# A change to a kernel

A Trainium2 kernel in Tile for eight cores. Each change is traced through the code before it is run; then its result is given, and at the end why.

## The inputs

From the reference program:

~~~python
kernel_name = 'mk_seq_postln_d1_jaxref_r4_6ea376'
~~~

The reference program's inputs, by name, type and shape, before any split over the cores:

~~~text
L0_attn_x: bfloat16 [1, 4096, 256]
L0_attn_Wqkv_w: bfloat16 [256, 256]
L0_attn_Wqkv_b: bfloat16 [256]
L0_attn_U: bfloat16 [16, 32]
L0_attn_Wo_w: bfloat16 [256, 256]
L0_ffn_w1_w: bfloat16 [1024, 256]
L0_ffn_w1_s: bfloat16 [1024]
L0_ffn_w2_w: bfloat16 [1024, 256]
L0_ffn_w2_s: bfloat16 [1024]
L0_ffn_h1_w: bfloat16 [1024, 1024]
L0_ffn_h1_s: bfloat16 [1024]
L0_ffn_h2_w: bfloat16 [1024, 1024]
L0_ffn_h2_s: bfloat16 [1024]
L0_ffn_w3_w: bfloat16 [256, 1024]
L0_ffn_w3_s: bfloat16 [256]
~~~

## The kernel

This version passes the check below. Parts that the changes do not touch are left out, as marked.

~~~python
from contextlib import ExitStack
import numpy as np
import concourse.bass as bass
from concourse import mybir
from concourse.kernels.custom_comms.mesh import tile_mesh_allgather_device, tile_mesh_alltoall_device
F32 = mybir.dt.float32
BF16 = mybir.dt.bfloat16
F32R = mybir.dt.float32r
I32 = mybir.dt.int32
ALU = mybir.AluOpType
ACTF = mybir.ActivationFunctionType
AX = mybir.AxisListType
ET = mybir.EngineType
GROUPS = [list(range(8))]
MAGIC = 12582912.0
SHIFT = 60.0
SCORE_BOUND = 136.0
MEAN_BOUND = 16.0
def input_shard_spec():
    c = ("core_a", "core_b", "hbm")
    return {
        "L0_attn_x": (None, c, None),
# ... lines 23 to 32 left out
def _tables():
    half = 8
    inv = (np.float32(1.0) / np.power(np.float32(10000.0), np.arange(half, dtype=np.float32) / np.float32(half))).astype(np.float32)
    ang = (np.arange(4096, dtype=np.float32)[:, None] * inv[None, :]).astype(np.float32)
    c, s = np.cos(ang.astype(np.float64)), np.sin(ang.astype(np.float64))
    rope = np.concatenate([c, s, -s, c], axis=1).astype(np.float32)
    p = np.arange(128)
    cp = np.zeros((128, 425), np.float32)
    cp[:, :128] = np.eye(128)
    for h in range(2):
        for s4 in range(4):
            cp[:, 128 + h * 4 + s4] = (p // 16) == (2 * s4 + h)
    cp[:, 136] = np.where(p % 32 == 16, -4.0 * SHIFT, 0.0)
    for g in range(4):
        for i in range(32):
            cp[32 * g + i, 137 + i] = 1.0
    cp[:, 169:297] = (p[:, None] // 16) == (p[None, :] // 16)
    cp[:, 297:425] = np.where(p % 32 == 16, -1.0, 0.0)[None, :]
    return rope, cp
def kernel(tc, ins, outs):
    nc = tc.nc
    V, G, S, PE = nc.vector, nc.gpsimd, nc.scalar, nc.tensor
    cols = [0.0]
    class T:
        @staticmethod
        def matmul(out, lhsT, rhs, **kw):
            cols[0] += float(np.prod(rhs.shape)) / 128.0
            return PE.matmul(out, lhsT=lhsT, rhs=rhs, **kw)
        @staticmethod
        def transpose(out, in_, identity):
            cols[0] += float(np.prod(in_.shape)) / 128.0
            return PE.transpose(out, in_, identity)
    rope_np, cp_np = _tables()
    rope_d = nc.inline_tensor(rope_np, name="rope_tab")
    cp_d = nc.inline_tensor(cp_np, name="const_pack")
    pid = nc.sync.partition_id()
# ... lines 69 to 71 left out
    C = es.enter_context(tc.sbuf_pool(name="const", bufs=1))
    PP = es.enter_context(tc.sbuf_pool(name="pw", bufs=4))
    AW = es.enter_context(tc.sbuf_pool(name="aw", bufs=2))
    def ctile(shape, dt, name):
        return C.tile(shape, dt, name=name, tag=name)
    x_sb = ctile([128, 4, 256], BF16, "x_sb")
    wq_sb = ctile([128, 2, 256], BF16, "wq_sb")
    wo_sb = ctile([128, 2, 256], BF16, "wo_sb")
    cp = ctile([128, cp_np.shape[1]], F32, "cp")
    bias_bc = ctile([128, 256], BF16, "bias_bc")
    u_sb = ctile([16, 32], BF16, "u_sb")
    ropeq = ctile([128, 4, 32], F32, "ropeq")
    raw_stack = ExitStack()
    RW = raw_stack.enter_context(tc.sbuf_pool(name="raw", bufs=1))
    es.callback(raw_stack.close)
    pre_stack = ExitStack()
    W = pre_stack.enter_context(tc.sbuf_pool(name="prew", bufs=2))
    ropek = W.tile([128, 2, 16, 32], F32, name="ropek", tag="ropek", bufs=1)
# ... lines 90 to 94 left out
    nc.sync.dma_start(out=x_sb[:, 1:4, :], in_=xr[:, 1:4, :])
    nc.sync.dma_start(out=ropeq[:], in_=rope_d[bass.ds(pid * 512, 512), :].rearrange("(t p) f -> p t f", p=128))
    nc.sync.dma_start(out=bias_bc[:], in_=ins["L0_attn_Wqkv_b"][:].partition_broadcast(128))
    nc.sync.dma_start(out=ropek[:], in_=rope_d[:, :].rearrange("(a p j) f -> p a j f", p=128, j=16))
    nc.sync.dma_start(out=wo_sb[:], in_=ins["L0_attn_Wo_w"][:, :].rearrange("(a p) f -> p a f", p=128))
    identf = cp[:, 0:128]
    shiftv = cp[:, 136:137]
# ... lines 102 to 112 left out
    KT = ctile([128, 4, 4, 128], F32R, "KT")
    vpad = ctile([128, 4, 16, 32], BF16, "vpad")
    GM = ctile([128, 8, 128], F32R, "GM")
    GB = ctile([128, 128], F32R, "GB")
    qsend0 = W.tile([128, 8, 32], F32R, name="qsend0", tag="qsend0", bufs=1)
    qrecv0 = W.tile([128, 8, 32], F32R, name="qrecv0", tag="qrecv0", bufs=1)
    qsend1 = W.tile([128, 8, 96], F32R, name="qsend1", tag="qsend1", bufs=1)
    qrecv1 = W.tile([128, 8, 96], F32R, name="qrecv1", tag="qrecv1", bufs=1)
    kpad = W.tile([128, 4, 16, 32], F32R, name="kpad", tag="kpad", bufs=1)
    ma = ctile([128, 4], F32, "ma")
    nq2 = ctile([128, 4, 2, 8], F32, "nq2")
    wqT = ctile([128, 2, 256], BF16, "wqT")
    woT = ctile([128, 2, 256], BF16, "woT")
    alq = ctile([128, 256], F32, "alq")
    alo = ctile([128, 256], F32, "alo")
    flag_i = ctile([1, 1], I32, "flag_i")
    wall = ctile([128, 8, 22, 128], BF16, "wall")
    x2 = ctile([128, 4, 256], F32, "x2")
    xT = ctile([128, 2, 512], BF16, "xT")
    ysend = [C.tile([128, 8, 32], F32, name=f"ysend{t}", tag="ysend", bufs=2) for t in range(4)]
    yrecv = [C.tile([128, 8, 32], F32, name=f"yrecv{t}", tag="yrecv", bufs=2) for t in range(4)]
    G.memset(kpad[:].bitcast(F32), 0.0)
    G.memset(vpad[:], 0.0)
    onek = cp[:, 0:64]
    G.memset(vpad[:, :, :, 16:17], 1.0)
    G.tensor_copy(kpad[:, :, :, 16:17], ones_f[:, 0:64].rearrange("p (a b c) -> p a b c", a=4, b=16))
    tern = {}
    def tern_a(w_sb, ps, tag, nm):
        rs = W.tile([128, 2], F32, name=f"rs{nm}", tag="t_rs")
        V.tensor_reduce(out=rs[:], in_=w_sb[:], axis=AX.X, op=ALU.add, apply_absolute_value=True)
        pt = ps.tile([128, 2], F32, name=f"tp{nm}", tag=tag)
        T.matmul(pt[:, 0:2], lhsT=ones_f[:], rhs=rs[:], start=True, stop=True)
        thr = W.tile([128, 2], F32, name=f"thr{nm}", tag="t_thr")
        V.tensor_reduce(out=thr[:, 0:1], in_=pt[:, 0:2], axis=AX.X, op=ALU.add)
        V.tensor_scalar(out=thr[:, 1:2], in0=thr[:, 0:1], scalar1=-0.05 / 65536.0, scalar2=None, op0=ALU.mult)
        V.tensor_scalar(out=thr[:, 0:1], in0=thr[:, 0:1], scalar1=0.05 / 65536.0, scalar2=None, op0=ALU.mult)
        tern[nm] = (rs, thr)
    def tern_b(w_sb, nm):
        rs, thr = tern[nm]
        le = W.tile([128, 512], BF16, name=f"le{nm}", tag="t_le", bufs=1)
        sg = W.tile([128, 2, 256], BF16, name=f"sg{nm}", tag="t_sg", bufs=1)
        wf = w_sb[:].rearrange("p a f -> p (a f)")
        V.tensor_scalar(out=le[:], in0=wf, scalar1=thr[:, 1:2], scalar2=None, op0=ALU.is_le)
        V.scalar_tensor_tensor(out=sg[:].rearrange("p a f -> p (a f)"), in0=wf, scalar=thr[:, 0:1], in1=le[:], op0=ALU.is_ge, op1=ALU.subtract)
        tern[nm] = (rs, sg)
    def tern_c(wT, ps, tag, nm, evac):
        rs, sg = tern[nm]
        pt2 = ps.tile([128, 2, 256], BF16, name=f"tq{nm}", tag=tag)
        for ic in range(2):
            for a in range(2):
                T.transpose(pt2[:, ic, a * 128 : (a + 1) * 128], sg[:, a, ic * 128 : (ic + 1) * 128], ident[:])
        if evac == "act":
            S.activation(wT[:], pt2[:], ACTF.Copy)
        else:
            V.tensor_copy(wT[:], pt2[:])
    def tern_d(al, ps, tag, nm, evac):
        rs = tern[nm][0]
        dg = W.tile([128, 2, 128], F32, name=f"dg{nm}", tag="t_dg", bufs=1)
        for a in range(2):
            G.tensor_scalar(out=dg[:, a, :], in0=identf, scalar1=rs[:, a : a + 1], scalar2=None, op0=ALU.mult)
        pa = ps.tile([128, 256], F32, name=f"ta{nm}", tag=tag)
        T.matmul(pa[:], lhsT=ones_f[:], rhs=dg[:].rearrange("p a f -> p (a f)"), start=True, stop=True)
        if evac == "act":
            S.activation(al[:], pa[:], ACTF.Copy, scale=1.0 / (256.0 * 7.0))
        else:
            V.tensor_scalar(out=al[:], in0=pa[:], scalar1=1.0 / (256.0 * 7.0), scalar2=None, op0=ALU.mult)
    proj_of = {}
    qi_of = {}
    qiT_of = {}
    def rt_q1(t):
        src = x_sb[:, t, :]
        V.tensor_reduce(out=ma[:, t : t + 1], in_=src, axis=AX.X, op=ALU.max, apply_absolute_value=True)
        V.tensor_scalar(out=ma[:, t : t + 1], in0=ma[:, t : t + 1], scalar1=1e-6, scalar2=None, op0=ALU.max)
        rc = W.tile([128, 2], F32, name=f"rc{t}", tag="rc")
        V.reciprocal(rc[:, 0:1], ma[:, t : t + 1])
        V.tensor_scalar(out=rc[:, 1:2], in0=rc[:, 0:1], scalar1=-1.0, scalar2=None, op0=ALU.mult)
        qi = W.tile([128, 256], BF16, name=f"qi{t}", tag="qi")
        V.tensor_scalar(out=qi[:], in0=src, scalar1=rc[:, 0:1], scalar2=1.0, op0=ALU.mult, op1=ALU.min)
        qi_of[t] = (qi, rc)
    def rt_q2(t):
        qi, rc = qi_of[t]
        A = W.tile([128, 256], F32, name=f"qa{t}", tag="qa", bufs=1)
        V.scalar_tensor_tensor(out=A[:], in0=qi[:], scalar=ma[:, t : t + 1], in1=x_sb[:, t, :], op0=ALU.mult, op1=ALU.subtract)
        V.scalar_tensor_tensor(out=A[:], in0=A[:], scalar=rc[:, 1:2], in1=qi[:], op0=ALU.mult, op1=ALU.add)
        V.tensor_scalar(out=A[:], in0=A[:], scalar1=7.0, scalar2=MAGIC, op0=ALU.mult, op1=ALU.add)
        V.tensor_scalar(out=qi[:], in0=A[:], scalar1=MAGIC, scalar2=-8.0, op0=ALU.subtract, op1=ALU.max)
    def rt_T(t, ps, tag, evac):
        qi, _ = qi_of[t]
        qiT = W.tile([128, 2, 128], BF16, name=f"qiT{t}", tag="qiT")
        pt = ps.tile([128, 2, 128], BF16, name=f"xt{t}", tag=tag)
        for ic in range(2):
            T.transpose(pt[:, ic, :], qi[:, ic * 128 : (ic + 1) * 128], ident[:])
        if evac == "act":
            S.activation(qiT[:], pt[:], ACTF.Copy)
        else:
            V.tensor_copy(qiT[:], pt[:])
        qiT_of[t] = qiT
    def rt_P(t, ps, tag):
        qiT = qiT_of[t]
        pp = ps.tile([128, 256], F32, name=f"pj{t}", tag=tag)
        for ic in range(2):
            T.matmul(pp[:], lhsT=qiT[:, ic, :], rhs=wqT[:, ic, :], start=(ic == 0), stop=(ic == 1))
        proj = W.tile([128, 256], F32, name=f"proj{t}", tag="proj")
        V.scalar_tensor_tensor(out=proj[:], in0=pp[:], scalar=ma[:, t : t + 1], in1=alq[:], op0=ALU.mult, op1=ALU.mult)
        V.tensor_tensor(out=proj[:], in0=proj[:], in1=bias_bc[:], op=ALU.add)
        proj_of[t] = proj
    def rot(eng, proj, A_of, out, tg, t):
        pv = proj[:].rearrange("p (h i e) -> p h i e", h=16, e=2)
        qa = W.tile([128, 16, 2, 8], F32, name=f"{tg}a{t}", tag=f"{tg}a", bufs=1)
        qb = W.tile([128, 16, 2, 8], F32, name=f"{tg}b{t}", tag=f"{tg}b", bufs=1)
        eng.tensor_tensor(out=qa[:], in0=pv[:, :, :, 0].unsqueeze(2).to_broadcast([128, 16, 2, 8]), in1=A_of(0), op=ALU.mult)
        eng.tensor_tensor(out=qb[:], in0=pv[:, :, :, 1].unsqueeze(2).to_broadcast([128, 16, 2, 8]), in1=A_of(1), op=ALU.mult)
        out(qa, qb)
    def rt_rotq(t):
        dst = qsend0[:] if t == 0 else qsend1[:, :, (t - 1) * 32 : t * 32]
        def fin(qa, qb):
            V.tensor_tensor(out=dst, in0=qa[:].rearrange("p (c h) e i -> p c (h e i)", h=2), in1=qb[:].rearrange("p (c h) e i -> p c (h e i)", h=2), op=ALU.add)
        rot(V, proj_of[t], lambda k: ropeq[:, t, 16 * k : 16 * k + 16].rearrange("p (e i) -> p e i", e=2).unsqueeze(1).to_broadcast([128, 16, 2, 8]), fin, "rq", t)
    def rt_rotk(t, eng=G):
        def fin(qa, qb):
            eng.tensor_tensor(out=kpad[:, t, :, 0:16].rearrange("p j (e i) -> p j e i", e=2), in0=qa[:], in1=qb[:], op=ALU.add)
        rot(eng, proj_of[t], lambda k: ropek[:, t % 2, :, 16 * k : 16 * k + 16].rearrange("p j (e i) -> p j e i", e=2), fin, "rk", t)
    def rt_v(t, eng):
        src = proj_of[t][:].rearrange("p (j d) -> p j d", j=16)
        if eng == "act":
            S.activation(vpad[:, t, :, 0:16], src, ACTF.Copy)
        else:
            V.tensor_copy(vpad[:, t, :, 0:16], src)
    def rt_KT(t, jqs, ps, tag, evac):
        n = len(jqs)
        pk = ps.tile([128, n, 128], F32R, name=f"kt{t}{jqs[0]}", tag=tag)
        for i, jq in enumerate(jqs):
            T.transpose(pk[:, i, :], kpad[:, t, jq * 4 : jq * 4 + 4, :].rearrange("p j d -> p (j d)"), identr[:])
        dst = KT[:, t, jqs[0] : jqs[0] + n, :]
        if evac == "act":
            S.activation(dst, pk[:].bitcast(F32), ACTF.Copy)
        else:
            V.tensor_copy(dst, pk[:])
    qs_of = {}
    def q_T(t, ps, tag):
        if t == 0:
            src = qrecv0[:].rearrange("p s f -> p (s f)")
        else:
            qr2 = W.tile([128, 8, 32], F32R, name=f"qr2{t}", tag="qr2", bufs=3)
            G.tensor_copy(qr2[:], qrecv1[:, :, (t - 1) * 32 : t * 32])
            src = qr2[:].rearrange("p s f -> p (s f)")
        return src
    def q_T2(t, src, ps, tag):
        pt = ps.tile([128, 2, 128], F32R, name=f"qt{t}", tag=tag)
        for b in range(2):
            T.transpose(pt[:, b, :], src[:, b * 128 : b * 128 + 128], identr[:])
        qs = AW.tile([128, 2, 128], F32R, name=f"qs{t}", tag="qs")
        V.tensor_copy(qs[:], pt[:])
        qs_of[t] = qs
    def q_M(t, h, sp, ps, tag, evac):
        qs = qs_of[t]
        pq = ps.tile([128, 2, 2, 128], F32, name=f"pq{t}{h}{sp}", tag=tag)
        for i in range(2):
            T.matmul(pq[:, i, :, :].rearrange("p b n -> p (b n)"), lhsT=GM[:, h * 4 + sp * 2 + i, :], rhs=qs[:].rearrange("p b n -> p (b n)"), start=True, stop=True)
        dst = qT[:, h, t, :, sp * 256 : sp * 256 + 256].rearrange("p b (s n) -> p s b n", s=2)
        if evac == "act":
            S.activation(dst, pq[:], ACTF.Identity, bias=shiftv)
        else:
            V.tensor_scalar(out=dst, in0=pq[:], scalar1=shiftv, scalar2=None, op0=ALU.add)
    def q_N(t, ps, tag):
        qs = qs_of[t]
        pn = ps.tile([128, 2, 128], F32, name=f"pn{t}", tag=tag)
        for b in range(2):
            T.matmul(pn[:, b, :], lhsT=qs[:, b, :], rhs=GB[:], start=True, stop=True)
        cpy = W.tile([128, 256], F32, name=f"nc{t}", tag="ncp", bufs=1)
        V.tensor_copy(cpy[:], pn[:].rearrange("p b n -> p (b n)"))
        V.tensor_tensor(out=cpy[:], in0=cpy[:], in1=cpy[:], op=ALU.mult)
        V.tensor_reduce(out=nq2[:, t, :, :], in_=cpy[:].rearrange("p (b g d) -> p b g d", b=2, g=8), axis=AX.X, op=ALU.add)
    with tc.psum_pool(name="pre", bufs=8) as PS:
        tern_a(wq_sb, PS, "pp", "q")
        rt_q1(0)
        tern_b(wq_sb, "q")
        tern_c(wqT, PS, "pp", "q", "act")
        rt_q2(0)
        tern_d(alq, PS, "pp", "q", "act")
        rt_T(0, PS, "pp", "act")
        rt_P(0, PS, "pp")
        rt_rotq(0)
        tile_mesh_alltoall_device(tc, qrecv0[:], qsend0[:], replica_groups=GROUPS)
        pu = PS.tile([32, 16], BF16, name="pu", tag="pp")
        T.transpose(pu[:], u_sb[:], ident[0:16, 0:16])
        uT = W.tile([32, 8, 16], BF16, name="uT", tag="uT", bufs=1)
        V.tensor_copy(uT[:], pu[:].unsqueeze(1).to_broadcast([32, 8, 16]))
        uT4 = W.tile([32, 4, 32], BF16, name="uT4", tag="uT4", bufs=1)
        G.memset(uT4[:], 0.0)
        V.tensor_copy(uT4[:, :, 0:16], uT[:, 0:4, :])
        uTf = uT[:].rearrange("p c d -> p (c d)")
        pg = PS.tile([128, 2, 128], F32, name="pg", tag="pp")
        T.matmul(pg[:, 0, :], lhsT=uTf, rhs=uT4[:].rearrange("p c d -> p (c d)"), start=True, stop=True)
        T.matmul(pg[:, 1, :], lhsT=uTf, rhs=uTf, start=True, stop=True)
        for i in range(4):
            S.activation(GM[:, i, :], pg[:, 0, :], ACTF.Copy, scale=cp[:, 128 + i : 129 + i])
        rt_rotk(0, V)
        rt_v(0, "act")
        rt_KT(0, (0, 1, 2, 3), PS, "pp", "act")
        src0 = q_T(0, PS, "pp")
        q_T2(0, src0, PS, "pp")
        for sp in range(2):
            q_M(0, 0, sp, PS, "pp", "act" if sp == 0 else "dve")
        for i in range(4, 8):
            S.activation(GM[:, i, :], pg[:, 0, :], ACTF.Copy, scale=cp[:, 128 + i : 129 + i])
        V.tensor_tensor(out=GB[:], in0=pg[:, 1, :], in1=cp[:, 169:297], op=ALU.mult)
        rt_q1(1)
        rt_q2(1)
        rt_T(1, PS, "pp", "dve")
        rt_P(1, PS, "pp")
        rt_rotk(1)
        rt_v(1, "dve")
    w1_sb = RW.tile([128, 256], BF16, name="w1_sb", tag="w1")
    w2_sb = RW.tile([128, 256], BF16, name="w2_sb", tag="w2")
    h1_sb = RW.tile([128, 1024], BF16, name="h1_sb", tag="h1")
    h2_sb = RW.tile([128, 1024], BF16, name="h2_sb", tag="h2")
    w3_sb = RW.tile([128, 2, 128], BF16, name="w3_sb", tag="w3")
    wpack = RW.tile([128, 22, 128], BF16, name="wpack", tag="wpack")
    for dst, nm in ((w1_sb, "L0_ffn_w1_w"), (w2_sb, "L0_ffn_w2_w"), (h1_sb, "L0_ffn_h1_w"), (h2_sb, "L0_ffn_h2_w")):
        nc.sync.dma_start(out=dst[:], in_=ins[nm][:, :])
    s_bc = RW.tile([128, 6, 128], BF16, name="s_bc", tag="s_bc")
    for i, nm in enumerate(("L0_ffn_w1_s", "L0_ffn_w2_s", "L0_ffn_h1_s", "L0_ffn_h2_s")):
        nc.sync.dma_start(out=s_bc[:, i, :], in_=ins[nm][:].partition_broadcast(128))
    nc.sync.dma_start(out=s_bc[:, 4:6, :].rearrange("p a n -> p (a n)"), in_=ins["L0_ffn_w3_s"][:].partition_broadcast(128))
    nc.sync.dma_start(out=w3_sb[:], in_=ins["L0_ffn_w3_w"][:, :].rearrange("(a p) f -> p a f", p=128))
    ps_stack = ExitStack()
    PSS = ps_stack.enter_context(tc.psum_pool(name="ps_s", bufs=2, reuse_waits="tile"))
    PSX = ps_stack.enter_context(tc.psum_pool(name="ps_x", bufs=2, reuse_waits="tile"))
    man = tc.manual_schedule(engines={ET.PE, ET.DVE, ET.Activation})
    man.__enter__()
    BGP = {"ps": PSX, "tag": "x"}
    def bt(shape, dt, nm):
        return BGP["ps"].tile(shape, dt, name=nm, tag=BGP["tag"])
    done = set()
    def PEW(delay=1, span=1):
        return ("pe", delay, span, None)
    def PEC():
        return ("cont", 1, 1, None)
    def DV(delay=1):
        return ("dv", delay, 1, None)
    def WAITFOR(key, delay=0):
        return ("wait", delay, 1, key)
    def co_rt(t):
        yield DV()
        rt_q1(t)
        yield DV()
        rt_q2(t)
        yield PEW(1)
        rt_T(t, PSX, "x", "dve")
        yield PEW()
        rt_P(t, PSX, "x")
        yield DV()
        rt_rotk(t)
        rt_rotq(t)
        yield DV()
        rt_v(t, "dve")
        done.add(f"rot{t}")
        yield PEW(3)
        rt_KT(t, (0, 1), PSX, "x", "dve")
        yield PEW()
        rt_KT(t, (2, 3), PSX, "x", "dve")
        done.add(f"kt{t}")
    def co_rt1():
        yield PEW()
        rt_KT(1, (0, 1), PSX, "x", "dve")
        yield PEW()
        rt_KT(1, (2, 3), PSX, "x", "dve")
        yield DV(1)
        rt_rotq(1)
        done.add("rot1")
    def co_wo():
        yield PEW(6)
        tern_a(wo_sb, PSX, "x", "o")
        yield DV(1)
        tern_b(wo_sb, "o")
        yield PEW(1)
        tern_c(woT, PSX, "x", "o", "dve")
        yield PEW(1)
        tern_d(alo, PSX, "x", "o", "dve")
        done.add("wo")
    def co_q():
        for sp in range(2):
            yield PEW()
            q_M(0, 1, sp, PSX, "x", "dve")
        yield PEW()
        q_N(0, PSX, "x")
        for t in range(1, 4):
            yield WAITFOR(f"rot{t}")
        yield DV()
        tile_mesh_alltoall_device(tc, qrecv1[:], qsend1[:], replica_groups=GROUPS)
        done.add("qx")
        srcs = [None] * 4
        yield DV(3)
        for t in range(1, 4):
            srcs[t] = q_T(t, PSX, "x")
        for t in range(1, 4):
            yield PEW(2 if t == 1 else 1)
            q_T2(t, srcs[t], PSX, "x")
            for h in range(2):
                for sp in range(2):
                    yield PEW()
                    q_M(t, h, sp, PSX, "x", "dve")
            yield PEW()
            q_N(t, PSX, "x")
        done.add("q")
    def co_flag():
        for t in range(2, 4):
            yield WAITFOR(f"kt{t}")
        yield DV()
        sqt = W.tile([128, 2, 16, 32], F32, name="ksq", tag="ropek", bufs=1)
        sq = sqt[:].rearrange("p a j f -> p (a j f)").rearrange("p (t j d) -> p t j d", t=4, j=16)
        kv = kpad[:].bitcast(F32)[:, :, :, 0:16]
        G.tensor_tensor(out=sq, in0=kv, in1=kv, op=ALU.mult)
        ksum = W.tile([128, 4, 16], F32, name="ksum", tag="ksum", bufs=1)
        V.tensor_reduce(out=ksum[:], in_=kv.rearrange("p t j d -> p t d j"), axis=AX.X, op=ALU.add)
        yield DV(3)
        nk2 = W.tile([128, 4, 16], F32, name="nk2", tag="nk2", bufs=1)
        V.tensor_reduce(out=nk2[:], in_=sq, axis=AX.X, op=ALU.add)
        yield WAITFOR("q")
        yield DV()
        red = W.tile([128, 4], F32, name="red", tag="red", bufs=1)
        V.tensor_reduce(out=red[:, 0:2], in_=nq2[:].rearrange("p t b (s h) -> p h (t b s)", h=2), axis=AX.X, op=ALU.max)
        V.tensor_reduce(out=red[:, 2:4], in_=nk2[:].rearrange("p (h a) j -> p h (a j)", h=2), axis=AX.X, op=ALU.max)
        yield PEW()
        pr = bt([128, 256], F32, "pr")
        T.transpose(pr[0:4, 0:128], red[:], identf)
        T.matmul(pr[0:1, 128:192], lhsT=ones_f[:, 0:1], rhs=ksum[:].rearrange("p t d -> p (t d)"), start=True, stop=True)
        col = W.tile([4, 1], F32, name="col", tag="col", bufs=1)
        V.tensor_reduce(out=col[:], in_=pr[0:4, 0:128], axis=AX.X, op=ALU.max)
        kb = W.tile([1, 64], F32, name="kb", tag="kb", bufs=1)
        V.tensor_copy(kb[:], pr[0:1, 128:192])
        kv4 = kb[:].rearrange("p (h a d) -> p h a d", h=2, a=2)
        kb1 = W.tile([1, 2, 16], F32, name="kb1", tag="kb1", bufs=1)
        V.tensor_tensor(out=kb1[:], in0=kv4[:, :, 0, :], in1=kv4[:, :, 1, :], op=ALU.add)
        V.tensor_tensor(out=kb1[:], in0=kb1[:], in1=kb1[:], op=ALU.mult)
        yield PEW()
        pr2 = bt([1, 4], F32, "pr2")
        T.matmul(pr2[:], lhsT=col[:], rhs=identf[0:4, 0:4], start=True, stop=True)
        mm = W.tile([1, 4], F32, name="mm", tag="mm", bufs=1)
        V.tensor_copy(mm[:], pr2[:])
        kb2 = W.tile([1, 2], F32, name="kb2", tag="kb2", bufs=1)
        V.tensor_reduce(out=kb2[:], in_=kb1[:], axis=AX.X, op=ALU.add)
        u = W.tile([1, 2, 2], F32, name="uu", tag="uu", bufs=1)
        V.tensor_tensor(out=u[:, 0, :], in0=mm[:, 0:2], in1=mm[:, 2:4], op=ALU.mult)
        V.tensor_tensor(out=u[:, 1, :], in0=mm[:, 0:2], in1=kb2[:], op=ALU.mult)
        V.tensor_scalar(out=u[:, 0, :], in0=u[:, 0, :], scalar1=float((4.0 * SCORE_BOUND) ** 2), scalar2=None, op0=ALU.is_le)
        V.tensor_scalar(out=u[:, 1, :], in0=u[:, 1, :], scalar1=float((4.0 * MEAN_BOUND * 4096.0) ** 2), scalar2=None, op0=ALU.is_le)
        okf = W.tile([1, 1], F32, name="okf", tag="okf", bufs=1)
        V.tensor_reduce(out=okf[:], in_=u[:].rearrange("p a b -> p (a b)"), axis=AX.X, op=ALU.min)
        V.tensor_copy(flag_i[:], okf[:])
        done.add("flag")
    def co_wt():
        jobs = []
        for i, (src, nb) in enumerate(((w1_sb, 2), (w2_sb, 2), (h1_sb, 8), (h2_sb, 8))):
            for f0 in range(0, nb, 4):
                jobs.append(([src[:, f * 128 : (f + 1) * 128] for f in range(f0, min(f0 + 4, nb))], i))
        jobs.append(([w3_sb[:, a, :] for a in range(2)], 4))
        i0 = 0
        for j, (blks, si) in enumerate(jobs):
            n = len(blks)
            yield PEW(8 if j == 0 else 1)
            pt = bt([128, 4, 128], F32, f"wt{j}")
            for i in range(n):
                T.matmul(pt[:, i, :], lhsT=blks[i], rhs=ident[:], start=True, stop=True)
            sc_b = s_bc[:, 4:6, :] if si == 4 else s_bc[:, si : si + 1, :].to_broadcast([128, n, 128])
            if si == 0:
                V.scalar_tensor_tensor(out=wpack[:, i0 : i0 + n, :], in0=pt[:, 0:n, :], scalar=0.5, in1=sc_b, op0=ALU.mult, op1=ALU.mult)
            else:
                V.tensor_tensor(out=wpack[:, i0 : i0 + n, :], in0=pt[:, 0:n, :], in1=sc_b, op=ALU.mult)
            i0 += n
        yield WAITFOR("qx")
        yield DV(5)
        tile_mesh_allgather_device(tc, wall[:].rearrange("p r k n -> p r (k n)"), wpack[:].rearrange("p k n -> p (k n)"), "R p f -> S p R f", replica_groups=GROUPS)
        done.add("wt")
    fw = {}
    def co_fin(t, h, b, sb):
        yield PEW(2)
        fin = bt([128, 4, 32], F32, f"fi{t}{h}{b}")
        for s4 in range(4):
            T.matmul(fin[:, s4, :], lhsT=sb[:, s4 * 128 : (s4 + 1) * 128], rhs=selr[:], start=True, stop=True)
        rec = AW.tile([128, 4], F32, name=f"re{t}{h}{b}", tag="re")
# ... lines 495 to 508 left out
    def ln_stats(src, nm):
        st = AW.tile([128, 6], F32, name=f"st{nm}", tag="ln_st")
        mv = AW.tile([128, 2], F32, name=f"mv{nm}", tag="ln_mv")
        V.bn_stats(out=st[:], in_=src)
        V.bn_aggr(out=mv[:], in_=st[:])
        ve = AW.tile([128, 1], F32, name=f"ve{nm}", tag="ln_ve")
        G.tensor_scalar(out=ve[:], in0=mv[:, 1:2], scalar1=1e-5, scalar2=None, op0=ALU.add)
        rs = AW.tile([128, 1], F32, name=f"rsd{nm}", tag="ln_rs")
        G.tensor_tensor(out=rs[:], in0=ve[:], in1=nhalf[:, 0:1], op=ALU.pow)
        return mv, rs
    def ln_apply(out, src, mv, rs):
        V.tensor_scalar(out=out, in0=src, scalar1=mv[:, 0:1], scalar2=rs[:], op0=ALU.subtract, op1=ALU.mult)
    def co_post(t):
# ... lines 522 to 524 left out
        ym = AW.tile([128, 2], F32, name=f"ym{t}", tag="ym")
        V.tensor_reduce(out=ym[:, 0:1], in_=y, axis=AX.X, op=ALU.max, apply_absolute_value=True)
        V.tensor_scalar(out=ym[:, 0:1], in0=ym[:, 0:1], scalar1=1e-6, scalar2=None, op0=ALU.max)
        V.reciprocal(ym[:, 1:2], ym[:, 0:1])
        yield DV()
        A = AW.tile([128, 256], F32, name=f"yA{t}", tag="yA", bufs=1)
        yi = AW.tile([128, 256], BF16, name=f"yi{t}", tag="yi", bufs=1)
        V.tensor_scalar(out=A[:], in0=y, scalar1=ym[:, 1:2], scalar2=1.0, op0=ALU.mult, op1=ALU.min)
        V.tensor_scalar(out=A[:], in0=A[:], scalar1=7.0, scalar2=MAGIC, op0=ALU.mult, op1=ALU.add)
        V.tensor_scalar(out=yi[:], in0=A[:], scalar1=MAGIC, scalar2=-8.0, op0=ALU.subtract, op1=ALU.max)
# ... lines 535 to 538 left out
        yT = AW.tile([128, 2, 128], BF16, name=f"yT{t}", tag="yT", bufs=1)
# ... lines 540 to 544 left out
        r = AW.tile([128, 256], F32, name=f"r{t}", tag="res")
        V.scalar_tensor_tensor(out=r[:], in0=po[:], scalar=ym[:, 0:1], in1=alo[:], op0=ALU.mult, op1=ALU.mult)
        yield DV()
        V.tensor_tensor(out=r[:], in0=r[:], in1=x_sb[:, t, :], op=ALU.add)
        mv, rs = ln_stats(r[:], f"a{t}")
        yield DV(2)
        ln_apply(x2[:, t, :], r[:], mv, rs)
        x2b = AW.tile([128, 256], BF16, name=f"x2b{t}", tag="x2b", bufs=1)
# ... lines 553 to 559 left out
    def ftile(shape, dt, nm, tag, bufs=1):
        return fw["p"].tile(shape, dt, name=nm, tag=tag, bufs=bufs)
    def w_of(kind, m, k):
        return wall[:, m, {"w1": 0, "w2": 2, "h1": 4, "h2": 12}[kind] + k, :]
    def fillers(columns):
        n = int(columns // 512)
        if n > 0 and not ("tail" in done):
            pd = bt([128, 512], F32, f"fl{len(fill_names)}")
            fill_names.append(0)
            for _ in range(n):
                PE.matmul(pd[:], lhsT=ident[:], rhs=wqT[:].rearrange("p a f -> p (a f)"), start=True, stop=True)
    fill_names = []
    ff = {}
    def ff_tiles(nm, N):
        ff[nm] = tuple(ftile([128, 8, N], dt, f"{k}{nm}", f"{k}{N}") for k, dt in (("u", F32), ("th", BF16), ("hA", BF16), ("wv", BF16))) + (N,)
# ... lines 575 to 600 left out
        nm = f"b{ts[0]}"
# ... lines 602 to 617 left out
    def h_layer(nm, li):
        u, th, hA, _, N = ff[nm]
        src, kind = ((hA, "h1"), (th, "h2"))[li]
        for m in range(8):
            yield PEW(1, 2 if N == 256 else 1)
            p = bt([128, N], F32, f"h{nm}{li}{m}")
            for kk in range(8):
                if kk == 4 and N == 256:
                    yield PEC()
                T.matmul(p[:], lhsT=w_of(kind, m, kk), rhs=src[:, kk, :], start=(kk == 0), stop=(kk == 7))
            V.tensor_copy(u[:, m, :], p[:])
    def gelu_of(nm, li):
        u, th, hA, _, N = ff[nm]
        S.activation((th if li == 0 else hA)[:], u[:], ACTF.Gelu)
        done.add(f"{nm}g{li + 1}")
# ... lines 633 to 646 left out
    def co_out(t, src, i):
# ... lines 648 to 653 left out
        r = AW.tile([128, 256], F32, name=f"r2{t}", tag="res")
        V.tensor_tensor(out=r[:], in0=po[:], in1=x2[:, t, :], op=ALU.add)
        yield DV()
        mv, rs = ln_stats(r[:], f"b{t}")
# ... lines 658 to 662 left out
        ov = out_d[0, :, :].rearrange("(r t p) f -> p r t f", r=8, p=128)
        nq = 4 if t == 3 else 1
        for q in range(nq):
            w = 8 // nq
            eng = nc.sync if q % 2 == 0 else nc.scalar
            if t != 3:
                eng = nc.sync
            eng.dma_start(out=ov[:, q * w : (q + 1) * w, t, :], in_=obr[:, q * w : (q + 1) * w, :])
    def co_tail3():
        yield WAITFOR("post3")
# ... lines 673 to 678 left out
        for m0 in range(0, 8, 2):
# ... lines 680 to 685 left out
            ms = slice(m0, m0 + 2)
            S.activation(th[:, ms, :], p[:, :, 0, :], ACTF.Tanh)
            V.tensor_copy(u[:, ms, :], p[:, :, 0, :])
            V.tensor_tensor(out=wv[:, ms, :], in0=p[:, :, 1, :], in1=u[:, ms, :], op=ALU.mult)
            V.scalar_tensor_tensor(out=hA[:, ms, :], in0=th[:, ms, :], scalar=1.0, in1=wv[:, ms, :], op0=ALU.add, op1=ALU.mult)
        src, dst = hA, hB
        for li, kind in enumerate(("h1", "h2")):
            for m0 in range(0, 8, 2):
                p = bt([128, 2, N], F32, f"h3{li}{m0}")
                for i in range(2):
                    for kk in range(8):
                        T.matmul(p[:, i, :], lhsT=w_of(kind, m0 + i, kk), rhs=src[:, kk, :], start=(kk == 0), stop=(kk == 7))
                S.activation(dst[:, m0 : m0 + 2, :], p[:], ACTF.Gelu)
            src, dst = dst, src
        yield from co_out(t, src, 0)
    active = []
    def spawn(gen, n, front=False):
        e = {"g": gen, "r": None, "t": 0}
        advance(e, n)
        if e["g"] is not None:
            if front:
                active.insert(0, e)
            else:
                active.append(e)
    def advance(e, n):
        try:
            kind, delay, span, key = next(e["g"])
            e["r"] = (kind, n + delay, span, key)
        except StopIteration:
            e["g"] = None
    def settle(e, n):
        while e["g"] is not None and e["r"][0] == "wait" and e["r"][3] in done:
            advance(e, n)
    block_ends = set()
    def run_step(n, pe_ok):
        pe, dv = 1, 1
        for e in list(active):
            if e["g"] is not None and e["r"][0] == "cont":
                advance(e, n)
                pe -= 1
        for e in list(active):
            settle(e, n)
            if e["g"] is None:
                continue
            kind, ready, span, key = e["r"]
            if ready > n:
                continue
            if kind == "pe" and pe > 0 and not any((n + i) in block_ends for i in range(span)):
                advance(e, n)
                pe -= 1
            elif kind == "dv" and dv > 0:
                advance(e, n)
                dv -= 1
            settle(e, n)
        active[:] = [e for e in active if e["g"] is not None]
    def drain(n):
        while active:
            progress = False
            for e in list(active):
                if e["g"] is None:
                    continue
                settle(e, n)
                if e["g"] is not None and e["r"][0] != "wait":
                    advance(e, n)
                    progress = True
                settle(e, n)
            active[:] = [e for e in active if e["g"] is not None]
            if not progress:
                break
    def s_mm(dst, t, h, b, kt):
        rtl, jq, g = kt // 16, (kt // 4) % 4, kt % 4
        PE.matmul(dst, lhsT=KT[32 * g : 32 * g + 32, 2 * h + rtl, jq, :], rhs=qT[32 * g : 32 * g + 32, h, t, b, :], start=True, stop=True)
    def pv_mm(a, h, kt, p):
        g = kt % 4
        PE.matmul(a[32 * g : 32 * g + 32, :], lhsT=vpad[:, 2 * h + kt // 16, kt % 16, :], rhs=p, start=(kt < 4), stop=(kt >= 28))
    sb0 = {}
    def true_max_path(psA, psB, acc):
        M = AW.tile([128, 64], F32, name="rowmax", tag="sl_m", bufs=1)
        pm = AW.tile([128, 4], F32, name="partmax", tag="sl_p", bufs=1)
        E = AW.tile([64, 128], F32, name="pick", tag="sl_e", bufs=1)
        MT = AW.tile([64, 128], F32, name="maxT", tag="sl_mt", bufs=1)
        qf = qT[:].rearrange("p h t b n -> p (h t b n)")
        kf = KT[:].rearrange("p r a n -> p (r a n)")
        tmp = AW.tile([128, 128], F32R, name="sl_tmp", tag="sl_tmp", bufs=1)
        vtmp = AW.tile([128, 128], BF16, name="sl_vtmp", tag="sl_vtmp", bufs=1)
        for h in range(2):
            with tc.For_i(0, 32, 1) as i:
                V.tensor_copy(tmp[:], qf[:, bass.ds(i * 128 + h * 4096, 128)])
                for part in range(2):
                    dst = psA if part == 0 else psB
                    js = range(3) if part == 0 else range(3)
                    for k in js:
                        j = part * 3 + k
                        g, rtl = j % 4, j // 4
                        PE.matmul(dst[:, k, :], lhsT=tmp[32 * g : 32 * g + 32, :], rhs=KT[32 * g : 32 * g + 32, 2 * h + rtl, :, :].rearrange("p a n -> p (a n)"), start=True, stop=True)
                    V.tensor_reduce(out=pm[:, part : part + 1], in_=dst[:].rearrange("p a n -> p (a n)"), axis=AX.X, op=ALU.max)
                for k in range(2):
                    j = 6 + k
                    g, rtl = j % 4, j // 4
                    PE.matmul(psA[:, k, :], lhsT=tmp[32 * g : 32 * g + 32, :], rhs=KT[32 * g : 32 * g + 32, 2 * h + rtl, :, :].rearrange("p a n -> p (a n)"), start=True, stop=True)
                V.tensor_reduce(out=pm[:, 2:3], in_=psA[:, 0:2, :].rearrange("p a n -> p (a n)"), axis=AX.X, op=ALU.max)
                V.tensor_reduce(out=M[:, bass.ds(i + h * 32, 1)], in_=pm[:, 0:3], axis=AX.X, op=ALU.max)
        PE.transpose(psA[0:64, 0, 0:128], M[:], identf)
        V.tensor_copy(MT[:], psA[0:64, 0, 0:128])
        with tc.For_i(0, 64, 1) as i:
# ... lines 791 to 794 left out
        p = PP.tile([128, 3, 512], BF16, name="rp", tag="p")
        vf = vpad[:].rearrange("p r j d -> p (r j d)")
        for h in range(2):
            for b in range(2):
                V.memset(sb0[(h, b)][:].bitcast(F32), 0.0)
                with tc.For_i(0, 8, 1) as i:
                    V.tensor_copy(tmp[:], kf[:, bass.ds(i * 128 + h * 1024, 128)])
                    V.tensor_copy(vtmp[:], vf[:, bass.ds(i * 128 + h * 1024, 128)])
                    for half in range(2):
                        for k in range(2):
                            g = half * 2 + k
                            PE.matmul(psA[:, k, :], lhsT=tmp[32 * g : 32 * g + 32, :], rhs=qT[32 * g : 32 * g + 32, h, 0, b, :], start=True, stop=True)
                        S.activation(p[:, 0:2, :], psA[:, 0:2, :], ACTF.Exp, scale=0.25)
                        for k in range(2):
                            g = half * 2 + k
                            PE.matmul(psB[32 * g : 32 * g + 32, 0, :], lhsT=vtmp[:, g * 32 : g * 32 + 32], rhs=p[:, k, :], start=True, stop=True)
                    V.tensor_tensor(out=sb0[(h, b)][:], in0=psB[:, 0, :], in1=sb0[(h, b)][:].bitcast(F32), op=ALU.add)
        for n, ps in ((n_first, psA), (n_first + 1, psB)):
            for i, (t, h, b, kt) in enumerate(groups[n]):
                s_mm(ps[:, i, :], t, h, b, kt)
    groups = []
    for part in ((0,), (1, 2, 3)):
# ... lines 817 to 819 left out
    NG = len(groups)
# ... lines 821 to 827 left out
    def emit_S(n, fill=True):
        ps = PSS.tile([128, 3, 512], F32, name=f"s{n}", tag="s")
        need = int(np.ceil(((1152 if 1 < n < 9 else 768) - cols[0]) / 64)) * 64
        cols[0] = 0.0
        while fill and need > 0:
            w = min(need, 512)
            PE.matmul(ps[:, 0, 0:w], lhsT=ident[:], rhs=wqT[:].rearrange("p a f -> p (a f)")[:, 0:w], start=True, stop=True)
            need -= w
        for i, (t, h, b, kt) in enumerate(groups[n]):
            s_mm(ps[:, i, :], t, h, b, kt)
        sc[n] = ps
    def emit_E(n):
        ps, m = sc.pop(n), len(groups[n])
        p = PP.tile([128, 3, 512], BF16, name=f"p{n}", tag="p")
        S.activation(p[:, 0:m, :], ps[:, 0:m, :], ACTF.Exp, scale=0.25)
        ptile[n] = p
    def emit_PV(n, step):
        p = ptile.pop(n)
        for i, (t, h, b, kt) in enumerate(groups[n]):
            if kt == 0:
                acc[(t, h, b)] = PSX.tile([128, 512], F32, name=f"a{t}{h}{b}", tag="x")
            a = acc[(t, h, b)]
            pv_mm(a, h, kt, p[:, i, :])
            if kt == 31:
                sb = AW.tile([128, 512], F32R, name=f"ac{t}{h}{b}", tag="ac", bufs=4)
                V.tensor_copy(sb[:], a[:])
                if t == 0:
                    sb0[(h, b)] = sb
                    if h == 1 and b == 1:
                        return
                else:
                    spawn(co_fin(t, h, b, sb), step, front=True)
    spawn(co_rt1(), 0)
    spawn(co_q(), 0)
    spawn(co_rt(2), 0)
    spawn(co_rt(3), 0)
    spawn(co_flag(), 0)
    spawn(co_wo(), 0)
    spawn(co_wt(), 0)
    emit_S(0)
    emit_S(1)
    for n in range(n_first):
        emit_E(n)
        if n + 2 < n_first:
            emit_S(n + 2)
        if n >= 1:
            emit_PV(n - 1, n)
        run_step(n, True)
    emit_S(n_first, False)
    emit_S(n_first + 1, False)
    emit_PV(n_first - 1, n_first)
    nx = n_first
    while not {"flag", "wo"} <= done:
        nx += 1
        run_step(nx, True)
    ok = nc.values_load(flag_i[0:1, 0:1], min_val=0, max_val=1)
    with tc.If(ok == 0):
        true_max_path(sc[n_first], sc[n_first + 1], None)
    pre_stack.close()
    FW = es.enter_context(tc.sbuf_pool(name="fw", bufs=1))
    fw["p"] = FW
    n0 = n_first
    for h in range(2):
        for b in range(2):
            spawn(co_fin(0, h, b, sb0[(h, b)]), n0)
    for t in range(3):
        spawn(co_post(t), n0)
    spawn(co_gelu(), n0)
    spawn(co_ffn((2,)), n0)
    spawn(co_ffn((0, 1)), n0)
    for n in range(n0, NG):
        emit_E(n)
        if n + 2 < NG:
            emit_S(n + 2)
        if n > n0:
            emit_PV(n - 1, n)
        run_step(n, True)
    emit_PV(NG - 1, NG)
    n = NG
    while any(e["g"] is not None and e["r"][0] == "cont" for e in active):
        n += 1
        run_step(n, True)
    man.__exit__(None, None, None)
    ps_stack.close()
    PF = es.enter_context(tc.psum_pool(name="ff", bufs=8, reuse_waits="tile"))
    BGP["ps"], BGP["tag"] = PF, "pp"
    done.add("tail")
    drain(n)
    spawn(co_post(3), n)
    spawn(co_tail3(), n)
    drain(n)
    assert not active
    es.close()
~~~

## The check

Each version is built for the chip and then run in the instruction-level simulator with its race detector on. The run must end, and the outputs must be finite and agree with the reference within bounds. A version can fail by a data race, a semaphore race, a deadlock, NaN or inf, wrong values, a read of memory that it has not written, or a refusal by the build. The simulator fills memory that was never written with NaN and refuses most reads of bytes that still belong to an earlier tile. Tile gives a tile its slot at its first write; tiles of one tag take their slots in the order in which the code first writes them, while other ready work may be reordered; a deadlock over slots is found when the kernel is built.

## Change 1, to the kernel above

~~~diff
--- before.py
+++ after.py
@@ -51,8 +51,18 @@
     return rope, cp
 def kernel(tc, ins, outs):
     nc = tc.nc
-    V, G, S, PE = nc.vector, nc.gpsimd, nc.scalar, nc.tensor
+    G, S, PE = nc.gpsimd, nc.scalar, nc.tensor
     cols = [0.0]
+    load = [0.0]
+    class _DVE:
+        def __getattr__(self, name):
+            f = getattr(nc.vector, name)
+            def call(*a, **k):
+                n = [float(np.prod(v.shape[1:])) for v in list(a) + list(k.values()) if hasattr(v, "shape")]
+                load[0] += 80.0 + max(n) / (1.9 if name == "tensor_scalar" else 0.96)
+                return f(*a, **k)
+            return call
+    V = _DVE()
     class T:
         @staticmethod
         def matmul(out, lhsT, rhs, **kw):
@@ -137,9 +147,14 @@
     G.memset(vpad[:, :, :, 16:17], 1.0)
     G.tensor_copy(kpad[:, :, :, 16:17], ones_f[:, 0:64].rearrange("p (a b c) -> p a b c", a=4, b=16))
     tern = {}
-    def tern_a(w_sb, ps, tag, nm):
+    def tern_a(w_sb, ps, tag, nm, act=False):
         rs = W.tile([128, 2], F32, name=f"rs{nm}", tag="t_rs")
-        V.tensor_reduce(out=rs[:], in_=w_sb[:], axis=AX.X, op=ALU.add, apply_absolute_value=True)
+        if act:
+            junk = W.tile([128, 2, 256], BF16, name=f"jk{nm}", tag="t_jk", bufs=1)
+            for a in range(2):
+                S.activation(junk[:, a, :], w_sb[:, a, :], ACTF.Abs, accum_out=rs[:, a : a + 1])
+        else:
+            V.tensor_reduce(out=rs[:], in_=w_sb[:], axis=AX.X, op=ALU.add, apply_absolute_value=True)
         pt = ps.tile([128, 2], F32, name=f"tp{nm}", tag=tag)
         T.matmul(pt[:, 0:2], lhsT=ones_f[:], rhs=rs[:], start=True, stop=True)
         thr = W.tile([128, 2], F32, name=f"thr{nm}", tag="t_thr")
@@ -147,8 +162,17 @@
         V.tensor_scalar(out=thr[:, 1:2], in0=thr[:, 0:1], scalar1=-0.05 / 65536.0, scalar2=None, op0=ALU.mult)
         V.tensor_scalar(out=thr[:, 0:1], in0=thr[:, 0:1], scalar1=0.05 / 65536.0, scalar2=None, op0=ALU.mult)
         tern[nm] = (rs, thr)
-    def tern_b(w_sb, nm):
+    def tern_b(w_sb, nm, pool=False):
         rs, thr = tern[nm]
+        if pool:
+            le = W.tile([128, 512], BF16, name=f"lp{nm}", tag="t_lp", bufs=1)
+            ge = W.tile([128, 512], BF16, name=f"gp{nm}", tag="t_gp", bufs=1)
+            wf = w_sb[:].rearrange("p a f -> p (a f)")
+            G.tensor_scalar(out=le[:], in0=wf, scalar1=thr[:, 1:2], scalar2=None, op0=ALU.is_le)
+            G.tensor_scalar(out=ge[:], in0=wf, scalar1=thr[:, 0:1], scalar2=None, op0=ALU.is_ge)
+            G.tensor_tensor(out=ge[:], in0=ge[:], in1=le[:], op=ALU.subtract)
+            tern[nm] = (rs, ge[:].rearrange("p (a f) -> p a f", a=2))
+            return
         le = W.tile([128, 512], BF16, name=f"le{nm}", tag="t_le", bufs=1)
         sg = W.tile([128, 2, 256], BF16, name=f"sg{nm}", tag="t_sg", bufs=1)
         wf = w_sb[:].rearrange("p a f -> p (a f)")
@@ -223,11 +247,11 @@
         eng.tensor_tensor(out=qa[:], in0=pv[:, :, :, 0].unsqueeze(2).to_broadcast([128, 16, 2, 8]), in1=A_of(0), op=ALU.mult)
         eng.tensor_tensor(out=qb[:], in0=pv[:, :, :, 1].unsqueeze(2).to_broadcast([128, 16, 2, 8]), in1=A_of(1), op=ALU.mult)
         out(qa, qb)
-    def rt_rotq(t):
+    def rt_rotq(t, eng=G):
         dst = qsend0[:] if t == 0 else qsend1[:, :, (t - 1) * 32 : t * 32]
         def fin(qa, qb):
-            V.tensor_tensor(out=dst, in0=qa[:].rearrange("p (c h) e i -> p c (h e i)", h=2), in1=qb[:].rearrange("p (c h) e i -> p c (h e i)", h=2), op=ALU.add)
-        rot(V, proj_of[t], lambda k: ropeq[:, t, 16 * k : 16 * k + 16].rearrange("p (e i) -> p e i", e=2).unsqueeze(1).to_broadcast([128, 16, 2, 8]), fin, "rq", t)
+            eng.tensor_tensor(out=dst, in0=qa[:].rearrange("p (c h) e i -> p c (h e i)", h=2), in1=qb[:].rearrange("p (c h) e i -> p c (h e i)", h=2), op=ALU.add)
+        rot(eng, proj_of[t], lambda k: ropeq[:, t, 16 * k : 16 * k + 16].rearrange("p (e i) -> p e i", e=2).unsqueeze(1).to_broadcast([128, 16, 2, 8]), fin, "rq", t)
     def rt_rotk(t, eng=G):
         def fin(qa, qb):
             eng.tensor_tensor(out=kpad[:, t, :, 0:16].rearrange("p j (e i) -> p j e i", e=2), in0=qa[:], in1=qb[:], op=ALU.add)
@@ -237,7 +261,7 @@
         if eng == "act":
             S.activation(vpad[:, t, :, 0:16], src, ACTF.Copy)
         else:
-            V.tensor_copy(vpad[:, t, :, 0:16], src)
+            G.tensor_copy(vpad[:, t, :, 0:16], src)
     def rt_KT(t, jqs, ps, tag, evac):
         n = len(jqs)
         pk = ps.tile([128, n, 128], F32R, name=f"kt{t}{jqs[0]}", tag=tag)
@@ -292,7 +316,7 @@
         tern_d(alq, PS, "pp", "q", "act")
         rt_T(0, PS, "pp", "act")
         rt_P(0, PS, "pp")
-        rt_rotq(0)
+        rt_rotq(0, V)
         tile_mesh_alltoall_device(tc, qrecv0[:], qsend0[:], replica_groups=GROUPS)
         pu = PS.tile([32, 16], BF16, name="pu", tag="pp")
         T.transpose(pu[:], u_sb[:], ident[0:16, 0:16])
@@ -322,7 +346,12 @@
         rt_T(1, PS, "pp", "dve")
         rt_P(1, PS, "pp")
         rt_rotk(1)
-        rt_v(1, "dve")
+        rt_v(1, "act")
+        rt_rotq(1)
+        tern_a(wo_sb, PS, "pp", "o", act=True)
+        tern_b(wo_sb, "o", pool=True)
+        tern_c(woT, PS, "pp", "o", "act")
+        tern_d(alo, PS, "pp", "o", "act")
     w1_sb = RW.tile([128, 256], BF16, name="w1_sb", tag="w1")
     w2_sb = RW.tile([128, 256], BF16, name="w2_sb", tag="w2")
     h1_sb = RW.tile([128, 1024], BF16, name="h1_sb", tag="h1")
@@ -365,8 +394,7 @@
         yield DV()
         rt_rotk(t)
         rt_rotq(t)
-        yield DV()
-        rt_v(t, "dve")
+        rt_v(t, "pool")
         done.add(f"rot{t}")
         yield PEW(3)
         rt_KT(t, (0, 1), PSX, "x", "dve")
@@ -378,32 +406,19 @@
         rt_KT(1, (0, 1), PSX, "x", "dve")
         yield PEW()
         rt_KT(1, (2, 3), PSX, "x", "dve")
-        yield DV(1)
-        rt_rotq(1)
-        done.add("rot1")
-    def co_wo():
-        yield PEW(6)
-        tern_a(wo_sb, PSX, "x", "o")
-        yield DV(1)
-        tern_b(wo_sb, "o")
-        yield PEW(1)
-        tern_c(woT, PSX, "x", "o", "dve")
-        yield PEW(1)
-        tern_d(alo, PSX, "x", "o", "dve")
-        done.add("wo")
     def co_q():
         for sp in range(2):
             yield PEW()
             q_M(0, 1, sp, PSX, "x", "dve")
         yield PEW()
         q_N(0, PSX, "x")
-        for t in range(1, 4):
+        for t in range(2, 4):
             yield WAITFOR(f"rot{t}")
         yield DV()
         tile_mesh_alltoall_device(tc, qrecv1[:], qsend1[:], replica_groups=GROUPS)
         done.add("qx")
         srcs = [None] * 4
-        yield DV(3)
+        yield DV(4)
         for t in range(1, 4):
             srcs[t] = q_T(t, PSX, "x")
         for t in range(1, 4):
@@ -719,6 +734,7 @@
     block_ends = set()
     def run_step(n, pe_ok):
         pe, dv = 1, 1
+        load[0] = max(0.0, load[0] - 1331.0)
         for e in list(active):
             if e["g"] is not None and e["r"][0] == "cont":
                 advance(e, n)
@@ -729,6 +745,8 @@
                 continue
             kind, ready, span, key = e["r"]
             if ready > n:
+                continue
+            if load[0] > 1400.0 and e is not active[0]:
                 continue
             if kind == "pe" and pe > 0 and not any((n + i) in block_ends for i in range(span)):
                 advance(e, n)
@@ -862,7 +880,6 @@
     spawn(co_rt(2), 0)
     spawn(co_rt(3), 0)
     spawn(co_flag(), 0)
-    spawn(co_wo(), 0)
     spawn(co_wt(), 0)
     emit_S(0)
     emit_S(1)
@@ -877,7 +894,7 @@
     emit_S(n_first + 1, False)
     emit_PV(n_first - 1, n_first)
     nx = n_first
-    while not {"flag", "wo"} <= done:
+    while "flag" not in done:
         nx += 1
         run_step(nx, True)
     ok = nc.values_load(flag_i[0:1, 0:1], min_val=0, max_val=1)
~~~

### Trace

1. Hunks in order.
 - `V` becomes a `_DVE` proxy that adds to `load[0]` on each call.
 - `tern_a` gains `act`: tag `t_jk` (1 KiB) and two `S.activation(... ACTF.Abs, accum_out=rs[:, a:a+1])`.
 - `tern_b` gains `pool`: tags `t_lp`, `t_gp` (1 KiB each), three Pool operations.
 - `rt_rotq` takes `eng=G`; the non-"act" branch of `rt_v` uses Pool; `rt_rotq(0, V)`.
 - In the `pre` block: `rt_v(1, "act")`, `rt_rotq(1)`, and the whole `wo` ternary chain on `pp` banks.
 - `co_rt` loses one `DV()`; `co_rt1` loses its rotq; `co_wo`, "wo" and "rot1" go; `co_q` waits for rot2 and rot3 and uses `DV(4)`.
 - `run_step` subtracts 1331 per step and skips every entry but `active[0]` above 1400.
 - The flag loop waits for "flag" only.

2. Can the proxy fail? `max(n)` needs one argument with `shape`. All printed V calls pass access patterns, positionally or by keyword, and `T.matmul` already reads `rhs.shape`. `rt_rotk(0, V)` receives the proxy and calls `eng.tensor_tensor`, which resolves. The call is forwarded unchanged.

3. Is `rs` complete under `act`? Each activation sums 256 values of one `a` into one fp32 column; two columns cover `rs[:, 0:2]`, the same layout the reduce gave. `junk` halves are disjoint. The Trainium skill (ScalarE: Activation LUTs) lists abs as filler in every table set and says the activation can give an accumulator output. `rs` is then read by the matmul and by `tern_d`; Tile orders both.

4. Pool form of `tern_b`: inputs `w_sb`, `thr`, `le` and `ge` are all SBUF, so the rule against Pool touching PSUM is not met. The value is (w ≥ thr) − (w ≤ −thr), as before. `tern[nm]` holds a rearranged pattern [128,2,256]; `tern_c` indexes `sg[:, a, ic*128:...]`, legal on a pattern, as `kv4[:, :, 0, :]` is. The in-place subtract stays on the same partitions, so each Q7 core reads only what it wrote.

5. `rt_rotq` on Pool: `proj`, `ropeq`, `qa`, `qb`, `qsend1` are SBUF; float32r output from Pool already occurs in `rt_rotk` into `kpad`. `rt_v` on Pool copies `proj` to `vpad`, both SBUF. `rqa`/`rqb` have one slot, first written in order t = 0, 1, 2, 3, and each use ends inside its own call. `proj` has two slots: `proj3` takes the slot of `proj1`, whose readers (rotk, v, rotq of t=1) are all emitted in `pre`.

6. Removed keys: "rot1" was awaited by `co_q` only, now range(2,4); `rt_rotq(1)` is emitted before `co_q` exists, so `qsend1[:, :, 0:32]` is written before the alltoall. "wo" was awaited in the flag loop; `woT` and `alo` are now written in `pre`. The unseen opening of `co_post` might name it; not guessed.

7. Does the throttle make a consumer be emitted before its producer? This is the largest question. Load before step 0 from printed calls: tern q 857+962; q1/q2 of t=0 805+1124; proj 694; rotq 1041; uT 360; rotk 1041; q_T2 347; q_M 349; GB 213; t=1 805+1124+347+694; `thr` of wo 244. Sum ≈ 11007.

8. Steps by hand.
 - Step 0: 9676. Step 1: co_rt1, `active[0]`, emits KT(1) jq 0,1. Step 2: jq 2,3; co_rt1 ends.
 - Group 5 reads KT tile 1 first (kt 16), emitted at n=3. In time.
 - Steps 3 to 5: co_q is `active[0]`: q_M, q_M, q_N; load 5454. Then it waits for rot2 while load falls: 4123, 2792, 1461, and 130 at step 9.
 - Step 9: rt_q1(2); 10: rt_q2(2); 12: rt_T(2) (11 is in `block_ends`); 13: rt_P(2); 14: rotk, rotq, v, rot2 done. Tile 3 runs behind: rot3 at 16.
 - Step 17: KT(2) jq 0,1; 18: jq 2,3; 19 and 20: KT(3).

9. The group builder is partly left out (lines 817 to 819), but `if h == 1 and b == 1: return` fits h outermost. Then h=1 starts at unit 64, group 21, emitted at n=19 before that step's `run_step`. KT(2) jq 0,1 is there since step 17. Tile 3 is first read by unit 80, group 26, at n=24; written by 20. `vpad` tile 2 is read by PV(21) at n=22; written at 14. Unseen V calls in lines 102 to 112 could move this by a step; one step of slack exists.

10. `qT` for t=1: alltoall at 18, `DV(4)` gives 22, q_T2(1) at 24, q_M(1,0) at 25 and 26. `emit_S(n_first)` comes after step 42. q is done at 42, then the flag work at 44 to 46. The flag loop cannot spin for ever: load falls each step and `active[0]` is never skipped.

11. After the flag: `true_max_path` is traced through V, so its calls add load (roughly 16 to 17 thousand). About twelve steps from 43 then admit only `active[0]`. Does that hold `ac` slots too long? Four slots are held by `sb0`; the fifth `ac` tile is first written at PV(53), n=54. co_wt holds the front until its allgather at 51, then co_fin(0,0,0) is at the front and reads `sb0` from 52. The next needed slot is about eleven steps later. No cycle arises from the printed lines; the rest of co_fin is left out.

12. Does `pre_stack.close()` free something live? Flag implies kt2, kt3 and q, so co_rt and co_q are past their W uses; co_wt uses only RW, `wall` and PSUM. A late allgather reads `wpack` in RW, which stays open. wall's consumers need post0 or later, after 51.

13. Space: three 1 KiB tags, all in the pool closed before `fw`; the total cannot be formed. The `pp` tag gains three tiles in eight slots, each evacuated by ScalarE or VectorE in the order written, so no slot waits on a later reader.

14. Weighing: no fault found. The riskiest access is group 21's read of KT tile 2 at n=19 under the new gate, closed by `rt_KT(t, (0, 1), PSX, "x", "dve")` emitted at step 17. Remaining doubt lies in unseen waits and the unseen group loop. The forecast is that the version passes.

Verdict before the run: it passes the check (chance of passing: 77 in 100).

### Result

The version passed the check.

## Why change 1 passed

A near version deadlocked:

~~~text
concourse.bass_interp.DeadlockException: Deadlock detected!
Tile ac100_1441 (needed by I-1442, InstTensorCopy from kernel.py::63) is waiting for a slot of tag 'ac' of pool 'aw' (bufs=4); all of that tag's slots are held by ac000_527, ac001_712, ac010_887, ac011_1037.
If the tiles on a line above must be live at the same time, raise bufs= for their tag or give some of them another tag.
Core 0, ins I-1468, InstMatmult from kernel.py::70 deadlocked waiting for instruction I-1442, InstTensorCopy from kernel.py::63 to complete in instruction I-1468
[cut]
~~~

From that version to this one:

~~~diff
--- before.py
+++ after.py
@@ -60,5 +60,5 @@
             def call(*a, **k):
                 n = [float(np.prod(v.shape[1:])) for v in list(a) + list(k.values()) if hasattr(v, "shape")]
-                load[0] += 100.0 + max(n) / 0.96
+                load[0] += 80.0 + max(n) / (1.9 if name == "tensor_scalar" else 0.96)
                 return f(*a, **k)
             return call
@@ -747,5 +747,5 @@
             if ready > n:
                 continue
-            if load[0] > 650.0 and e is not active[0]:
+            if load[0] > 1400.0 and e is not active[0]:
                 continue
             if kind == "pe" and pe > 0 and not any((n + i) in block_ends for i in range(span)):
~~~

The near version broke at tag "ac". Its `bufs=4` slots hold the four `sb0` tiles, and after `true_max_path`, which also reads and rewrites them, only the `co_fin(0, h, b, ...)` entries read them out, through `lhsT=sb[...]`. The fifth tile, ac100, is written in `emit_PV(53)` at n=54. Inside `tc.manual_schedule` PE issues in the order written, so a `co_fin` matmul must be emitted before PE reaches a matmul that waits for that copy.

The gate `if load[0] > 1400.0 and e is not active[0]` can withhold them. Tracing the printed lines of `true_max_path` alone adds about 16,400, so for about eleven steps from 43 only `active[0]` advances. At first that is `co_wt`.

With 80 plus the two rates and 1400, `co_wt` emits its seven jobs at steps 10, 16, 21, 23 and 44 and, once the loop starts again at 43, at 45 and 46, and its allgather at 51. `co_fin(0, 0, 0)` leads from 52, two steps before the slot is needed (hand count; the rest of `co_fin` is left out).

The near version charged 100 plus n/0.96 and gated at 650. Its message names exactly this: ac100 waits while ac000, ac001, ac010 and ac011 hold every slot, and matmul I-1468 waits for copy I-1442. Counted by hand in the same way, its `co_wt` emits its last job at 51 and may issue its allgather only at 56; the flag is done at 52 and the loop starts again at 43, so `co_wt` holds the front through 53. At 54 `spawn(co_fin(t, h, b, sb), step, front=True)` puts `co_fin(1, 0, 0)` in front, and its matmul on ac100 is emitted before any `co_fin(0, ...)` matmul. I-1468 fits it: line 70 is the `PE.matmul` inside `T.matmul`, which `s_mm` and `pv_mm` do not use. The slot rule comes from the message, the gate from the code.

On a chip. No chip run of this version is shown, and a pass in the simulator leaves that open.

The trace in hindsight. The forecast was right. Step 11 decided it: it named the `ac` slots, the load from `true_max_path`, `co_wt` in front until 51, `co_fin` from 52 and the fifth tile at n=54; all recount. It passed over `front=True`, which at 54 puts `co_fin(1, 0, 0)` ahead of any `co_fin(0, ...)` still waiting. Step 14 nevertheless ranked group 21's read of KT tile 2 as riskiest, while the near run broke at `ac`.

Step 12 is false in "co_wt uses only RW, `wall` and PSUM": it also reads `ident[:]`, whose definition is left out. The 11007 of step 7 recounts to within ten (about 10,998: two of its items are a little high).

Steps 6, 9, 11 and 12 rested on left-out lines (`co_post`'s opening, the group loop, the rest of `co_fin`, the waits of `wall`'s consumers). The pass settles those doubts for the simulator.

To carry over. When a scheduler gate lets only the front entry advance, count by hand when the entries that free a full tag are emitted against the step that writes that tag's next tile. Include the load that traced but untaken branches add.
